# Graph network forward pass with layer normalisation, encoder, aggregation and dense layers

A Trainium2 kernel in raw Bass, and a series of changes to it. Each change is traced through the code, then its result is given.

`schedule` builds one list, `STEPS`, and each engine's block walks it in order, emitting its own part of each step; counting semaphores order the engines against each other. The sync engine loads `x` in tiles of 128 rows into a ring of six, the vector, scalar and Pool engines normalise them, and the matrix engine turns and encodes them in PSUM banks that are reused once `bank_free` says they have been read. Edges are gathered by indirect transfers and become window counts, and the aggregation runs in `NS = 3` passes with a `raw` reload between them. `cnt` is transposed into `a2` by ten DMA flips, eight in pass 0 and two in pass 1; during pass 1 the node degrees are finished and ten `rowsum` steps reduce `cnt` into `csum`. Weights are cut into a high and a low part, and `product` multiplies in three matmuls.

## The inputs

The reference program's inputs, by name, type and shape:

~~~text
x: float32 [1250, 1024]
src: int32 [20000]
dst: int32 [20000]
edge_weight: float32 [20000]
L0_gnn_wenc: float32 [500, 1024]
L0_gnn_benc: float32 [500]
L0_gnn_wdec: float32 [1024, 500]
L0_gnn_bdec: float32 [1024]
L0_gnn_conv_weight: float32 [500, 500]
L0_gnn_lin_weight: float32 [500, 500]
L1_gnn_W: float32 [1024, 1024]
L1_gnn_b: float32 [1024]
~~~

## The kernel

This version passes the check below. Parts that the changes do not touch are left out, as marked.

~~~python
from contextlib import ExitStack
import concourse.bass as bass
from concourse import mybir
ALU = mybir.AluOpType
ACT = mybir.ActivationFunctionType
AX = mybir.AxisListType.X
F32 = mybir.dt.float32
F32R = mybir.dt.float32r
F16 = mybir.dt.float16
BF16 = mybir.dt.bfloat16
I32 = mybir.dt.int32
U32 = mybir.dt.uint32
NODES, D, F, EDGES = 1250, 1024, 500, 20000
P = 128
T = 10
KD = D // P
KF = 4
FP = KF * P
B = 2 * P
NB = 5
S = 500
NS = 3
W = 25
NW = NODES // W
WS = S // W
WC = W * T
SUB = 5
SD = W // SUB
KC = SD * T
ROWS = NODES // SD
EP = 125
RG = ROWS // EP
ALIGN = 16
ROW = 128
HC = EDGES // ALIGN // EP
CH = EDGES // EP
RING = 3
UNITS = 4
STG = 4
XBANKS = 6
LATE = 2
XRING = 6
WPARTS = 3
LAG = 2
SIGS = 4
FIRST = 6
AHEAD = 2
OPEN = 4.0
PAIR = 2
HSCALE = 1024.0
MAGIC = 12582912.0
EPS = 1e-5
KEY, SLO, W1, W2, W3 = range(5)
NODESP = P * T
HK = KD // 2
LEFTS = 4
ZCOLS = 2 * P * NB
PRODUCTS = (
# ... lines 59 to 66 left out
NP = len(PRODUCTS)
FINAL = {out: p for p, (_, _, out) in enumerate(PRODUCTS)}
CHAIN = {p: max([q for q in range(p) if PRODUCTS[q][1] == PRODUCTS[p][1]], default=None) for p in range(NP)}
LEFT_SUMS = {2: ((0, 0), (1, 0), (0, 0)), 4: ((0, 1), (0, 1), (0, 0)), 5: ((0, 0), (1, 1), (0, 0))}
RIGHTS = (
# ... lines 72 to 79 left out
NK = len(RIGHTS) - 2
RIGHT_AT = ((1, 2), (1, 13), (13, 14), (24, 24), (None, 25), (None, 34), (None, 36))
TRADES = ((0, 2), (1, None), (2, 3), (None, 4), (3, None), (4, 5), (None, 6))
def tile_rows(t):
    return min(P, NODES - P * t)
def feat_rows(f):
    return min(P, F - P * f)
def block_cols(b):
    return min(B, NODES - B * b)
def agg_cols(n):
    return min(S, NODES - S * n)
def schedule():
    def turn(b):
        return [("t", b, q) for q in range(KD // 2)]
    def statistics(b):
        return [("stats", 2 * b), ("stats", 2 * b + 1), ("var", 2 * b, 2 * b + 2), ("scale", 2 * b, 2 * b + 2)]
    def norms(b):
        return [("norm", 2 * b), ("norm", 2 * b + 1)]
    def encoder(b):
        return [("e", b, f) for f in range(KF)]
    def mix(*lists):
        return [s for _, _, s in sorted(((j + 0.5) / len(l), i, s) for i, l in enumerate(lists) for j, s in enumerate(l))]
    cut_we = [("cut", "we", k) for k in range(KD)]
    cut_wc = [("cut", "wc", k) for k in range(KF)]
    cut_wl = [("cut", "wl", k) for k in range(KF)]
    opening = [("swl", 0, f) for f in range(KF)]
    t0 = turn(0)
    lo = [("lo", *s) for s in t0]
    steps = statistics(0)[:3] + [("starts",), ("idents",)] + statistics(0)[3:] + norms(0) + statistics(1)[:3] + cut_we[:1]
    steps += t0[:1] + statistics(1)[3:] + cut_we[1:2] + t0[1:2] + lo[:2] + cut_we[2:3] + t0[2:] + cut_we[3:4] + lo[2:]
    steps += cut_we[4:6] + norms(1)[:1] + cut_we[6:] + norms(1)[1:] + [("parts",)]
    dense = encoder(0)[:PAIR] + [("fields",)] + turn(1) + statistics(2) + norms(2) + encoder(0)[PAIR:] + [("edges",)]
    for b in range(1, NB):
        e = encoder(b)
        dense += e[:1] + (turn(b + 1) if b + 1 < NB else [])
        if b == NB - 2:
            dense += [("load", "wc")]
        if b + 2 < NB:
            dense += mix(e[1:], statistics(b + 2) + norms(b + 2))
        elif b + 1 < NB:
            dense += e[1:]
        else:
            dense += e[1:2] + mix(e[2:], cut_wc)
    dense += [("load", "wl")] + [("g", t) for t in range(4)] + mix(cut_wl, [("g", t) for t in range(4, T)]) + opening[:2]
    def due(w):
        return w + OPEN * (NW - w) / NW
    stream = [(0, ("hot", 0)), (0, ("hot", 1))]
    for w in range(NW):
        stream += [(due(w), ("win", w))]
        if w == WS + STG:
            stream += [(due(w), ("raw", 0))]
        if w + 2 < NW:
            stream += [(due(w), ("hot", w + 2))]
    begin = dense.index(("edges",)) + 1
    total, spent, late = sum(s[0] in ("e", "g", "swl") for s in dense[begin:]), 0, []
    for i, s in enumerate(dense + [("end",)]):
        while stream and i >= begin and (stream[0][0] * total <= spent * NW or s[0] == "end"):
            if stream[0][1] == ("hot", 0):
                steps += [("lo", *g) for g in late]
                late = []
            steps += [stream.pop(0)[1]]
# ... lines 141 to 153 left out
    for n in range(NS):
# ... lines 155 to 158 left out
        for k in range(T):
            steps += units[k + AHEAD:k + AHEAD + 1]
            steps += [("sk", n, k)]
            if n == 0:
                steps += [("degree", k)] + ([("flip", k)] if k < T - 2 else [])
            if (n, k) == (1, 0):
                steps += [("degrees",), ("row",), ("flip", T - 2), ("flip", T - 1)]
            if n == 1 and k > 2:
                steps += [("rowsum", sums.pop(0)) for _ in range(1 if k in (4, 6) else 2) if sums]
            if n == NS - 1 and k % 2 and k > 1:
                steps += [("cut", "wd", k // 2 - 1)]
        if n + 1 < NS:
            steps += [("raw", n + 1)] + ([("load", "wd")] if n == 1 else [])
        steps += [("s", n)]
    for t in range(T):
        steps += [("p", t), ("stats1", t), ("roots1", t), ("norm1", t)]
        if t:
            steps += [("h1lo", t - 1)]
    steps += [("h1lo", T - 1), ("load", "w1")]
# ... lines 178 to 204 left out
def build(nc, x, edge_rows, heads_dst, nat_src, nat_dst, nat_w,
          wenc, benc, wdec, wconv, wlin, w1, b1, out):
    adj = nc.dram_tensor("adj_scratch", (P, NW, WC), F32).ap()
    rest = nc.dram_tensor("rest_scratch", (P, T, NODES), F16).ap()
    row = nc.dram_tensor("row_scratch", (T, P), F32).ap()
    kept = nc.dram_tensor("right_scratch", (NK, P, 2, HK, D // 2), F32).ap()
    STEPS = schedule()
    banks_of, before_in_bank, accs, frees, his, last, turns = {}, {}, {}, {}, {}, {}, {}
    def bank_for(g, first, n):
        i = turns.get((first, n), 0)
        turns[first, n] = i + 1
        banks_of[g] = first + i % n
        before_in_bank[g] = last.get(banks_of[g])
        last[banks_of[g]] = g
    dense = (0, XBANKS)
    for s in STEPS:
# ... lines 221 to 233 left out
            for i in range(2):
                bank_for((*s, i), *dense)
        if s[0] in ("t", "e", "g", "z", "s", "p", "o", "edges"):
            parts = {"s": KF, "p": 2}.get(s[0])
            for g in [s] if parts is None else [(*s, i) for i in range(parts)]:
                accs[g] = len(accs)
                if s[0] != "z":
                    frees[g] = len(frees)
                if s[0] in ("t", "g", "s"):
                    his[g] = len(his)
    nth = {(p, b): p * NB + b for p in range(NP) for b in range(NB)}
    sums = {s: i + 1 for i, s in enumerate([s for s in STEPS if s[0] in ("fold", "sum")])}
    mixes = {s[1:]: i + 1 for i, s in enumerate([s for s in STEPS if s[0] == "mix"])}
    made = {p: i for i, (p, _, _) in enumerate(RIGHTS)}
    cuts = {s: i for i, s in enumerate([s for s in STEPS if s[0] == "cut"])}
    with ExitStack() as ctx:
        base = (nc.sbuf_base + 31) // 32 * 32
        def at(name, shape, dt, off):
            n = 1
            for s in shape[1:]:
                n *= s
            assert base + off + n * (2 if dt in (F16, BF16) else 4) <= nc.sbuf_usable_end, name
            return nc.alloc_sbuf_tensor_at(name, shape, dt, offset=base + off)
        def sem(name):
            return ctx.enter_context(nc.semaphore(name))
        top = [0]
        def small(name, shape, dt):
            n = 1
            for s in shape[1:]:
                n *= s
            off = top[0]
            top[0] += (n * (2 if dt in (F16, BF16) else 4) + 31) // 32 * 32
            return at(name, shape, dt, off)
# ... lines 267 to 274 left out
        ident = small("ident", [128, 128], F32)
        ident16 = small("ident16", [128, 128], F16)
        identb = small("identb", [128, 128], BF16)
        lane = small("lane", [128, 128], F32)
        pcol = small("pcol", [128, 1], F32)
        ones = small("ones", [128, 2], F32)
        ones16 = small("ones16", [128, 1], F16)
        benc_c = small("benc_c", [P, KF], F32)
        stats = small("stats", [P, 2, 2, 6], F32)
        mv = small("mv", [P, T, 2], F32)
        std = small("std", [P, T], F32)
        rstd = small("rstd", [P, T], F32)
        nbias = small("nbias", [P, T], F32)
# ... lines 288 to 303 left out
        R_HT = (top[0] + 31) // 32 * 32
        R_C = R_HT + 40000
        R_H0T = R_HT + 4 * KD * ZCOLS + 4 * 8192 + 1024
        R_STG = R_H0T + 32768
        R_RAW = R_STG + 4000 + SIGS * B * 4
        R_G = R_RAW + 20000
        R_OX = R_G + 40960
        R_X = R_OX + (RING * SUB * (256 + 8 * KC) + 31) // 32 * 32
        R_END = R_X + 4 * 4096
# ... lines 313 to 363 left out
            "wl": (at("wl_raw", [P, KF, F], F32, R_H0T + 8000), wl),
            "wd": (at("wd_raw", [P, KF, D], F32, R_C), wd),
        }
        bank = [ctx.enter_context(nc.psum_tensor(f"bank{i}", [128, 512], F32)) for i in range(8)]
        wbank = bank[XBANKS:]
        heads_in = sem("heads_in")
        before_ready = sem("before_ready")
        rows_in = sem("rows_in")
        benc_in = sem("benc_in")
        b1_in = sem("b1_in")
        x_in = [sem(f"x_in{t}") for t in range(T)]
        cut_in = {n: sem(f"{n}_in") for n in ("wc", "wl", "wd")}
        we_in = [sem(f"we_in{i}") for i in range(2)]
# ... lines 377 to 454 left out
        def acc_done(eng, g):
            eng.wait_ge(acc_ready, accs[g] + 1)
        def hi_done(eng, g):
            eng.wait_ge(hi_ready, his[g] + 1)
        def read_done(eng, g):
            if g[0] == "z":
                eng.wait_ge(zs_ready, KD * g[1] + g[2] + 1)
            else:
                eng.wait_ge(bank_free, frees[g] + 1)
        def cut_done(eng, name, k):
            eng.wait_ge(cut_ready[name], k + 1)
        def cut_lo(eng, ops, s):
            raw_w, parts = cut_of[s[1]]
            eng.wait_ge(cut_hi, cuts[s] + 1)
            ops.tensor_tensor(parts[1][:, s[2], :], raw_w[:, s[2], :], parts[0][:, s[2], :].bitcast(F32),
                              ALU.subtract).then_inc(cut_ready[s[1]], 1)
        def loaded(eng, name, k):
            eng.wait_ge(we_in[k * 2 // KD] if name == "we" else cut_in[name], 16)
        def side(b, place):
            t, h = place
            return zs[:, HK * h:HK * (h + 1), P * (2 * b + t):P * (2 * b + t + 1)]
        def slot_of(i):
            return (i + 1) % 2
        def left_free(eng, p, b):
            i = nth[p, b] - LEFTS
            if i >= 0:
                acc_done(eng, ("o", i // NB, i % NB))
        @block.sync
        def _(sp):
            def rows(a, t):
                return a[P * t:P * t + tile_rows(t), :]
            def load_raw(n, done):
                sp.dma_start(raw[:, 0:agg_cols(n) // W, :, :].rearrange("p w s d -> p w (s d)"),
                             adj[:, WS * n:WS * n + agg_cols(n) // W, :]).then_inc(done, 16)
            sp.dma_start(heads_i[:], heads_dst).then_inc(heads_in, 16)
            for t in range(XRING):
                sp.dma_start(h0[t][0:tile_rows(t), :], rows(x, t)).then_inc(x_in[t], 16)
                if t == 3:
                    for i in range(2):
                        ks = slice(KD // 2 * i, KD // 2 * (i + 1))
                        sp.dma_start(cut_of["we"][0][:, ks, :], wenc.rearrange("(k p) f -> p k f", p=P)[:, ks, :]).then_inc(we_in[i], 16)
            sp.dma_start(benc_c[:], benc).then_inc(benc_in, 16)
            for s in STEPS:
# ... lines 498 to 501 left out
                elif s[0] == "general":
                    for i in range(STG):
                        sp.wait_ge(stage_out[i], 16 * len(range(i, NW, STG)))
                    sp.wait_ge(missed_ready, 1)
                    m = sp.value_load(missed[0:1, 0:1], min_val=0, max_val=1)
# ... lines 507 to 525 left out
                elif s[:2] == ("load", "w1"):
                    def fourth(h):
                        return w1[512 * h[0]:512 * (h[0] + 1), 512 * h[1]:512 * (h[1] + 1)].rearrange("(k p) f -> p k f", p=P)
                    def bring(i):
                        _, first, minus = RIGHTS[i]
                        sp.dma_start(whole[slot_of(i)][:], fourth(first)).then_inc(w1_in[i], 16)
                        if minus and minus != "before":
                            sp.dma_start(second[slot_of(i)][:], fourth(minus)).then_inc(w1_in[i], 16)
                    acc_done(sp, ("p", T - 1, 1))
                    for i in range(2):
# ... lines 536 to 548 left out
                elif s[0] == "raw":
# ... lines 550 to 552 left out
                    else:
                        for i in range(STG):
                            sp.wait_ge(stage_out[i], 16 * len(range(i, WS, STG)))
                    load_raw(n, raw_in[n])
                elif s[0] == "row":
                    sp.wait_ge(dis_ready, 1)
                    with nc.allow_non_contiguous_dma("single words"):
                        sp.dma_start(row.rearrange("t p -> p t"), dis[:]).then_inc(row_out, 16)
                    sp.wait_ge(row_out, 16)
                    sp.dma_start(dis_row[:], row.rearrange("t p -> (t p)").unsqueeze(0).broadcast_to([P, NODESP])).then_inc(row_in, 16)
                elif s[0] == "flip":
                    k = s[1]
                    if k == 0:
                        sp.wait_ge(stage_ready, NW)
                        acc_done(sp, ("g", T - 1))
                        sp.wait_ge(blank, 1)
                    sp.wait_ge(loops_in, k + 1)
                    sp.dma_start(a2[:, :, P * k:P * (k + 1)], cnt[:, k, :], transpose=True).then_inc(flipped, 16)
                elif s == ("load", "wd"):
                    sp.wait_ge(rows_summed, T)
                    sp.wait_ge(flipped, 16 * T)
                    sp.dma_start(cut_of["wd"][0][:], wdec.rearrange("(k p) f -> p k f", p=P)).then_inc(cut_in["wd"], 16)
                elif s == ("s", NS - 1):
                    sp.wait_ge(wl_used, NS)
                    for t in range(T):
                        if t == 4:
                            sp.wait_ge(unit_ready, T * NS)
                        if t == T - 1:
                            acc_done(sp, ("s", NS - 1, KF - 1))
                        sp.dma_start(x1[t][0:tile_rows(t), :], rows(x, t)).then_inc(xb_in[t], 16)
                    sp.wait_ge(rows_summed, T)
                    sp.dma_start(b1_bc[:], b1.broadcast_to([P, D])).then_inc(b1_in, 16)
                elif s[0] == "layer1":
                    read_done(sp, ("p", T - 1, 1))
                    sp.wait_ge(rows_summed, T)
                    m = sp.value_load(missed[0:1, 0:1], min_val=0, max_val=1)
                    with sp.If(m != 0):
                        for b in range(NB):
                            if b:
                                sp.wait_ge(rest_used, b)
                            sp.dma_start(a2_rest[:, :, 0:block_cols(b)], rest[:, :, B * b:B * b + block_cols(b)]).then_inc(rest_in, 16)
# ... lines 594 to 604 left out
        def _(pool):
            def iota(o, pattern, first, step):
                nc.gpsimd.iota(o, pattern, base=first, channel_multiplier=step,
                               allow_small_or_imprecise_dtypes=True).then_inc(iotas, 1)
            iota(lane[:], [[1, 128]], 0, 0)
            iota(pcol[:], [[0, 1]], 0, 1)
            iota(firsts[:], [[SD, ROWS]], 0, 0)
            nc.gpsimd.memset(mv[:], 1.0).then_inc(iotas, 1)
            iota(wbase[:], [[-SD * EP, RG]], 0, -SD)
            iota(iota_s[:], [[1, 128]], 0, 0)
            iota(iota_k[:], [[1, WC]], 1, 0)
            nc.gpsimd.memset(epsc[:], EPS).then_inc(iotas, 1)
            nc.gpsimd.memset(ones[:], 1.0).then_inc(iotas, 1)
            nc.gpsimd.memset(ones16[:], 1.0).then_inc(iotas, 1)
            nc.gpsimd.memset(minus_half[:], -0.5).then_inc(iotas, 1)
            pool.wait_ge(iotas, 11)
            nc.gpsimd.memset(hT[0][96:128, KF - 1, :].bitcast(F32), 1.0).then_inc(bias_rows, 1)
            nc.gpsimd.memset(hT[1][96:128, KF - 1, :].bitcast(F32), 0.0).then_inc(bias_rows, 1)
            pool.wait_ge(bias_rows, 2)
            for s in STEPS:
                if s[0] == "starts":
                    pool.wait_ge(starts_ready, 1)
                    for j in range(RG):
                        nc.gpsimd.indirect_dma_start(edges[:, j, :, :].rearrange("p f e -> p (f e)"), None, edge_rows,
                                                     bass.IndirectOffsetOnAxis(ap=start[:, j:j + 1], axis=0)).then_inc(rows_in, 16)
                    nc.gpsimd.memset(cnt[:, :, NODES:NODESP], 0.0).then_inc(blank, 1)
                elif s[0] == "var":
                    t0, t1 = s[1:]
                    pool.wait_ge(var_ready, t0 // 2 + 1)
                    nc.gpsimd.tensor_tensor(std[:, t0:t1], dis[:, t0:t1], minus_half[:, 0:t1 - t0], ALU.pow).then_inc(power_ready, 1)
                elif s[0] == "general":
                    pool.wait_ge(missed_ready, 1)
                    m = pool.value_load(missed[0:1, 0:1], min_val=0, max_val=1)
                    with pool.If(m != 0):
                        pool.wait_ge(stage_ready, NW)
                        nc.gpsimd.memset(dacc[:], 0.0).then_inc(gen_deg, 1)
                        with pool.Fori(0, NW) as w:
                            pool.wait_ge(gen_deg, w + 1)
                            pool.wait_ge(gen_stage, 3 * w + 3)
                            nc.gpsimd.tensor_tensor(dacc[:], dacc[:], stage[:, 1, :], ALU.add).then_inc(gen_deg, 1)
                        pool.wait_ge(gen_deg, NW + 1)
                    pool.wait_ge(stage_ready, NW)
                elif s == ("load", "w1"):
                    acc_done(pool, ("p", T - 1, 1))
                    nc.gpsimd.memset(zs[:, :, NODES:ZCOLS], 0.0).then_inc(pad_ready, 1)
                elif s[0] == "z" and s[2] == 0:
                    b = s[1]
                    m = pool.value_load(missed[0:1, 0:1], min_val=0, max_val=1)
                    with pool.If(m != 0):
                        acc_done(pool, ("z", b - 1, KD - 1) if b else ("p", T - 1, 1))
                        pool.wait_ge(rest_sums, 1)
                        nc.gpsimd.dma_start(a2_rest[:, :, 0:block_cols(b)], rest[:, :, B * b:B * b + block_cols(b)]).then_inc(rest_again, 16)
                        pool.wait_ge(rest_again, 16 * (b + 1))
                    pool.wait_ge(stage_ready, NW)
                elif s[0] == "share":
                    t = s[1]
                    n = tile_rows(t)
                    pool.wait_ge(bt_ready, t + 1)
                    pool.wait_ge(h1_ready, T)
                    nc.gpsimd.tensor_tensor(x1[t][0:n, :], x1[t][0:n, :], bt[0:n, :], ALU.add).then_inc(xo_ready, 1)
        @block.scalar
        def _(act):
            act.wait_ge(iotas, 11)
            nc.scalar.activation(csum[:, 0:1], epsc[:], ACT.Sigmoid)
            for s in STEPS:
                if s[0] == "norm":
                    t = s[1]
                    n = tile_rows(t)
                    act.wait_ge(rstd_ready, t // 2 + 1)
                    nc.scalar.activation(h0[t % XRING][0:n, :], h0[t % XRING][0:n, :], ACT.Relu, bias=nbias[0:n, t:t + 1],
                                         scale=rstd[0:n, t:t + 1]).then_inc(relu_ready, 1)
                elif s[0] == "roots1":
                    t = s[1]
                    n = tile_rows(t)
                    act.wait_ge(mv_ready, T + t + 1)
                    nc.scalar.activation(std[0:n, t:t + 1], mv[0:n, t:t + 1, 1], ACT.Sqrt, bias=epsc[0:n, :]).then_inc(std_ready, 1)
                elif s[0] == "degrees":
                    act.wait_ge(deg_sums, 1)
                    nc.scalar.activation(dsq[:], deg[:], ACT.Sqrt).then_inc(dsq_ready, 1)
                elif s[0] == "cut":
                    raw_w, parts = cut_of[s[1]]
                    loaded(act, s[1], s[2])
                    nc.scalar.copy(parts[0][:, s[2], :], raw_w[:, s[2], :]).then_inc(cut_hi, 1)
                elif s[0] == "t":
                    b, q = s[1:]
# ... lines 690 to 695 left out
                elif s[0] == "e":
# ... lines 697 to 702 left out
                    if b == 0:
                        act.wait_ge(bias_rows, 2)
                    nc.scalar.activation(hT[0][0:m, f, B * b:B * b + n], bank[banks_of[s]][0:m, 0:n], ACT.Sigmoid,
                                         bias=benc_c[0:m, f:f + 1])
                    nc.scalar.activation(sig[0:m, i, 0:n], bank[banks_of[s]][0:m, 0:n], ACT.Sigmoid,
                                         bias=benc_c[0:m, f:f + 1]).then_inc(sig_ready, 1)
                elif s[0] == "g":
                    t = s[1]
# ... lines 711 to 713 left out
                elif s[0] == "parts":
                    act.wait_ge(rows_in, 16 * RG)
                    sf, df, a = [e[:] for e in er[0:3]]
                    nc.scalar.copy(fld[:, W1, :, :], edges[:, :, 2, :].bitcast(F32))
                    nc.scalar.activation(a, edges[:, :, 0, :], ACT.Copy, bias=-(P - 1) / (2.0 * P), scale=1.0 / P)
                    nc.scalar.copy(df, edges[:, :, 1, :])
                    nc.scalar.copy(sf, edges[:, :, 0, :]).then_inc(parts_ready, 1)
                elif s[0] == "edges":
                    act.wait_ge(cap_acc, 1)
# ... lines 723 to 775 left out
                elif s[0] == "norm1":
# ... lines 777 to 779 left out
                    nc.scalar.activation(h1[0][0:n, t, :], x1[t][0:n, :], ACT.Relu, bias=nbias[0:n, t:t + 1],
                                         scale=rstd[0:n, t:t + 1]).then_inc(h1_hi_ready, 1)
                    if t >= 2:
                        act.wait_ge(h1_ready, t - 1)
                    nc.scalar.activation(relu1[0:n, t % 2, :], x1[t][0:n, :], ACT.Relu, bias=nbias[0:n, t:t + 1],
                                         scale=rstd[0:n, t:t + 1]).then_inc(relu_ready, 1)
                elif s[0] == "z":
                    b, f = s[1:]
# ... lines 788 to 790 left out
                elif s[0] == "left":
                    p, b = s[1:]
                    left_free(act, p, b)
                    if p == 3:
                        act.wait_ge(summed, sums["fold", b])
                    elif p in LEFT_SUMS:
                        act.wait_ge(summed, sums["sum", p, b])
                    else:
                        act.wait_ge(zs_ready, KD * (b + 1))
# ... lines 800 to 809 left out
                elif s[0] == "share":
# ... lines 811 to 814 left out
                    if t >= 1:
                        act.wait_ge(xo_ready, t)
                    nc.scalar.activation(bt[0:n, :], b1_bc[0:n, :], ACT.Copy, scale=cb[0:n, t:t + 1]).then_inc(bt_ready, 1)
        @block.vector
        def _(dve):
            chain = [0]
            v = nc.vector
            def link(ins):
                chain[0] += 1
                ins.then_inc(vec, 1)
                dve.wait_ge(vec, chain[0])
            def divide(o, tmp, a, n):
                link(v.tensor_scalar(tmp, a, 1.0 / n, -(n - 1) / (2.0 * n), ALU.mult, ALU.add))
                link(v.tensor_scalar(o, tmp, MAGIC, MAGIC, ALU.add, ALU.subtract))
            def statistics(t, src, n, rows):
                for i in range(2):
                    if n > 1 and i == 0:
                        dve.wait_ge(mv_ready, n - 1)
                    ins = v.bn_stats(stats[0:rows, t % 2, i, :], src[:, 512 * i:512 * (i + 1)])
                link(ins)
                v.bn_aggr(mv[0:rows, t, :], stats[0:rows, t % 2, :, :].rearrange("p a b -> p (a b)")).then_inc(mv_ready, 1)
            def norm1(t):
                n = tile_rows(t)
                dve.wait_ge(mv_ready, T + t + 1)
                dve.wait_ge(std_ready, t + 1)
                r, m = rstd[0:n, t:t + 1], nbias[0:n, t:t + 1]
                link(v.reciprocal(r, std[0:n, t:t + 1]))
                link(v.tensor_tensor(r, r, dis_s[0:n, t:t + 1], ALU.mult))
                v.scalar_tensor_tensor(m, mv[0:n, t, 0:1], -1.0, r, ALU.mult, ALU.mult).then_inc(rstd_ready, 1)
            dve.wait_ge(iotas, 2)
            v.tensor_scalar(ident[:], lane[:], pcol[:], None, ALU.is_equal).then_inc(idents, 1)
            dve.wait_ge(iotas, 4)
            dve.wait_ge(heads_in, 16)
            link(v.tensor_copy(heads[:], heads_i[:]))
            for c in range(HC):
                ins = v.tensor_scalar(before[:, c, :], firsts[:], heads[:, c:c + 1], None, ALU.is_gt)
            ins.then_inc(before_ready, 1)
            for s in STEPS:
                if s[0] == "stats":
                    t = s[1]
                    n = tile_rows(t)
                    dve.wait_ge(x_in[t], 16)
                    statistics(t, h0[t % XRING][0:n, :], t, n)
                elif s[0] == "starts":
                    dve.wait_ge(starts_acc, 1)
                    link(v.tensor_scalar(start_f[:], wbank[1][0:EP, 2 * ROWS + 2:2 * ROWS + 2 + RG], -1.0, 0.0, ALU.add, ALU.max))
                    v.tensor_copy(start[:], start_f[:]).then_inc(starts_ready, 1)
                elif s[0] == "idents":
                    dve.wait_ge(iotas, 11)
                    v.tensor_scalar(ident16[:], lane[:], pcol[:], None, ALU.is_equal)
                    v.tensor_scalar(identb[:], lane[:], pcol[:], None, ALU.is_equal).then_inc(idents, 1)
                elif s[0] == "var":
                    t0, t1 = s[1:]
                    dve.wait_ge(iotas, 11)
                    dve.wait_ge(mv_ready, t1)
                    v.tensor_scalar(dis[:, t0:t1], mv[:, t0:t1, 1], EPS, None, ALU.add).then_inc(var_ready, 1)
                elif s[0] == "scale":
                    t0, t1 = s[1:]
                    y, q, var = std[:, t0:t1], dsq[:, t0:t1], dis[:, t0:t1]
                    dve.wait_ge(power_ready, t0 // 2 + 1)
                    link(v.scalar_tensor_tensor(q, y, -0.5, y, ALU.mult, ALU.mult))
                    link(v.tensor_tensor(q, q, var, ALU.mult))
                    link(v.scalar_tensor_tensor(rstd[:, t0:t1], q, 1.5, y, ALU.add, ALU.mult))
                    v.scalar_tensor_tensor(nbias[:, t0:t1], mv[:, t0:t1, 0], -1.0, rstd[:, t0:t1], ALU.mult, ALU.mult).then_inc(rstd_ready, 1)
                elif s[0] == "cut":
                    cut_lo(dve, v, s)
# ... lines 881 to 896 left out
                elif s == ("lo", "edges"):
                    s = s[1:]
                    acc_done(dve, s)
                    v.tensor_copy(wq[:, :, 2, :], bank[banks_of[s]][:, 0:ROWS].unsqueeze(2).broadcast_to([128, ROWS, 2])).then_inc(bank_free, 1)
                    dve.wait_ge(cols_ready, 1)
                    v.tensor_scalar(missed[:], wbank[0][0:1, 2 * ROWS:2 * ROWS + 1], float(EDGES), None, ALU.is_lt).then_inc(missed_ready, 1)
                elif s[0] == "hot":
                    w = s[1]
# ... lines 905 to 940 left out
                elif s[0] == "general":
                    dve.wait_ge(missed_ready, 1)
                    m = dve.value_load(missed[0:1, 0:1], min_val=0, max_val=1)
                    with dve.If(m != 0):
# ... lines 945 to 947 left out
                        def glink(ins):
                            n[0] += 1
                            ins.then_inc(gen_fields, 1)
                            dve.wait_ge(gen_fields, n[0])
# ... lines 952 to 965 left out
                        def keyed(m_, rel, hi_, width):
                            v.tensor_scalar(a, rel, 0.0, None, ALU.is_ge).then_inc(gen_fields, 1)
                            dve.wait_ge(gen_fields, m_ + 1)
                            v.scalar_tensor_tensor(a, rel, float(width), a, ALU.is_lt, ALU.mult).then_inc(gen_fields, 1)
                            dve.wait_ge(gen_fields, m_ + 2)
                            v.scalar_tensor_tensor(d_, hi_, float(width), rel, ALU.mult, ALU.add).then_inc(gen_fields, 1)
                            dve.wait_ge(gen_fields, m_ + 3)
                            v.scalar_tensor_tensor(key, d_, 1.0, a, ALU.add, ALU.mult).then_inc(gen_fields, 1)
# ... lines 974 to 997 left out
                        with dve.Fori(0, NW) as w:
# ... lines 999 to 1010 left out
                            dve.wait_ge(gen_rest, w * 2 + 1)
                            v.tensor_tensor(rest16[1][:], wbank[0][:, 0:WC], rest16[0][:], ALU.subtract).then_inc(gen_rest, 1)
                            dve.wait_ge(gen_out, w * 16 + NW * 16 + 16)
                        dve.wait_ge(gen_used, 2 * NW * CH + 1)
# ... lines 1015 to 1039 left out
                elif s[0] == "degrees":
# ... lines 1041 to 1045 left out
                    dve.wait_ge(deg_parts, T)
                    v.tensor_scalar(deg[:], deg[:], 1.0, None, ALU.add).then_inc(deg_sums, 1)
                    dve.wait_ge(dsq_ready, 1)
                    link(v.reciprocal(dis[:], dsq[:]))
# ... lines 1050 to 1073 left out
                    dve.wait_ge(h1_hi_ready, t + 1)
                    v.tensor_tensor(h1[1][0:n, t, :], relu1[0:n, t % 2, :], h1[0][0:n, t, :], ALU.subtract).then_inc(h1_ready, 1)
                elif s[0] == "rowsum":
                    k = s[1]
                    dve.wait_ge(row_in, 16)
                    dve.wait_ge(loops_in, k + 1)
                    if k:
                        dve.wait_ge(rows_summed, k)
                    v.scalar_tensor_tensor(weighted[:], cnt[:, k, 0:NODES], 1.0, dis_row[:, 0:NODES], ALU.mult, ALU.mult,
                                           accum_out=csum[:, k:k + 1]).then_inc(rows_summed, 1)
                elif s[0] == "bias":
                    dve.wait_ge(rows_summed, T)
                    m = dve.value_load(missed[0:1, 0:1], min_val=0, max_val=1)
                    with dve.If(m != 0):
# ... lines 1088 to 1100 left out
                elif s[0] == "sum":
                    p, b = s[1:]
                    place, one, other = LEFT_SUMS[p]
                    dve.wait_ge(summed, sums[s] - 1)
                    v.tensor_tensor(side(b, place), side(b, one), side(b, other), ALU.subtract).then_inc(summed, 1)
                elif s[0] == "mix":
# ... lines 1107 to 1143 left out
        def _(pe):
            def take(g):
                if before_in_bank[g] is not None:
                    read_done(pe, before_in_bank[g])
                elif banks_of[g] >= XBANKS:
                    pe.wait_ge(stage_ready, NW)
                return bank[banks_of[g]]
            def product(o, lhs, rhs, first, last):
                pe.matmul(o, lhs[0], rhs[0], start=first, stop=False, skip_group_check=True)
                pe.matmul(o, lhs[0], rhs[1], start=False, stop=False, skip_group_check=True)
                return pe.matmul(o, lhs[1], rhs[0], start=False, stop=last, skip_group_check=True)
            def layer1_z(o, b, f, tiles, parts):
                c = block_cols(b)
                for k in tiles:
# ... lines 1158 to 1169 left out
                return ins
            def layer1(parts):
                for s in STEPS[STEPS.index(("layer1",)) + 1:]:
                    if s[0] == "bias":
                        if len(parts) > 1:
# ... lines 1175 to 1177 left out
                            for b in range(NB):
                                pe.wait_ge(rest_in, 16 * (b + 1))
                                for k in range(T):
                                    n = tile_rows(k)
                                    for t in range(2 * b, 2 * b + 2):
                                        ins = pe.matmul(o[0:tile_rows(t), 2 * t:2 * t + 2],
                                                        a2_rest[0:n, k, P * (t - 2 * b):P * (t - 2 * b) + tile_rows(t)],
                                                        dis16[0:n, k, :], start=(b == 0 and k == 0 and t == 0), stop=(k == T - 1),
                                                        skip_group_check=True)
                                ins.then_inc(rest_used if b < NB - 1 else rest_sums, 1)
                            pe.wait_ge(cb_ready, 1)
                    elif s[0] == "z":
# ... lines 1190 to 1201 left out
                    elif s[0] == "o":
# ... lines 1203 to 1216 left out
                                          CHAIN[p] is None and k == 0, k == HK - 1)
                        ins.then_inc(acc_ready, 1)
            pe.wait_ge(iotas, 11)
            pe.wait_ge(before_ready, 1)
            for j in range(RG):
                for c in range(HC):
                    ins = pe.matmul(wbank[1][0:EP, 2 * ROWS + 2 + j:2 * ROWS + 3 + j], before[:, c, EP * j:EP * (j + 1)], ones16[0:EP, :],
                                    start=(j == 0 and c == 0), stop=(c == HC - 1), skip_group_check=True)
            ins.then_inc(starts_acc, 1)
            for s in STEPS:
                if s[0] == "edges":
                    pe.wait_ge(fields_ready, 1)
                    for i, (o, c) in enumerate(((wbank[0], 0), (wbank[0], ROWS), (wbank[1], 0), (wbank[1], ROWS), (take(s), 0))):
                        for j in range(RG):
                            ins = pe.matmul(o[:, c + EP * j:c + EP * (j + 1)], fld[:, i, j, :], identb[0:EP, 0:EP],
                                            start=(c == 0 and j == 0), stop=True, skip_group_check=True)
                        if i == 3:
                            ins.then_inc(fields_turned, 1)
                    ins.then_inc(acc_ready, 1)
# ... lines 1236 to 1296 left out
                        def pair(k, first):
                            pe.wait_ge(gen_pair, k + 1)
                            key, o = gen_key[:], wbank[0]
                            pe.matmul(o[:, 0:WC], gen_src[0][:], key, start=first, stop=False, skip_group_check=True)
                            for part in gen_src[1:]:
                                ins = pe.matmul(o[:, WC:2 * WC], part[:], key, start=False, stop=False, skip_group_check=True)
                            ins.then_inc(gen_used, 1)
                        def counted(k, first):
                            pe.wait_ge(gen_pair, k + NW * CH + 1)
                            pe.matmul(wbank[0][:, 0:WC], gen_src[0][:], gen_key[:], start=first, stop=False,
                                      skip_group_check=True).then_inc(gen_used, 1)
# ... lines 1308 to 1365 left out
def kernel(**inputs):
# ... lines 1367 to 1370 left out
    def rows(v, pad):
        v = np.concatenate([v, np.full(ROW + ALIGN, pad, v.dtype)]).view(np.int32)
        return np.lib.stride_tricks.sliding_window_view(v, ROW)[0:EDGES + ALIGN:ALIGN]
    def natural(v):
        return np.ascontiguousarray(v.reshape(EP, CH))
    def padded(v):
        return np.ascontiguousarray(np.concatenate([v, np.zeros((FP - len(v), *v.shape[1:]), v.dtype)]))
# ... lines 1378 to 1389 left out
    args = [nc.dram_tensor(n, v.shape, mybir.dt.from_np(v.dtype), kind="ExternalInput").ap() for n, v in arrays.items()]
    out = nc.dram_tensor("out", (NODES, D), F32, kind="ExternalOutput").ap()
# ... lines 1392 to 1395 left out
~~~

## The check

Each version is built for the chip and then run in the instruction-level simulator with its race detector on. The run must end, and the outputs must be finite and agree with the reference within bounds. A version can fail by a data race (a PSUM bank conflict among them), a semaphore race, a deadlock, NaN or inf, wrong values, a read of memory that it has not written, or a refusal by the build. The simulator fills memory that was never written with NaN and refuses most reads of bytes that still belong to an earlier tile.

## Change 1, to the kernel above

This one passes the check and is taken as given; a later change starts from it.

~~~diff
--- before.py
+++ after.py
@@ -162,13 +162,13 @@
             if n == 0:
                 steps += [("degree", k)] + ([("flip", k)] if k < T - 2 else [])
             if (n, k) == (1, 0):
-                steps += [("degrees",), ("row",), ("flip", T - 2), ("flip", T - 1)]
+                steps += [("degrees",), ("row",), ("flip", T - 2), ("flip", T - 1), ("load", "wd")]
             if n == 1 and k > 2:
-                steps += [("rowsum", sums.pop(0)) for _ in range(1 if k in (4, 6) else 2) if sums]
-            if n == NS - 1 and k % 2 and k > 1:
-                steps += [("cut", "wd", k // 2 - 1)]
+                steps += [("rowsum", sums.pop(0)) for _ in range(2 - k % 2)]
+            if n == NS - 1 and k % 2 == 0 and k // 2 < KF:
+                steps += [("cut", "wd", k // 2)]
         if n + 1 < NS:
-            steps += [("raw", n + 1)] + ([("load", "wd")] if n == 1 else [])
+            steps += [("raw", n + 1)]
         steps += [("s", n)]
     for t in range(T):
         steps += [("p", t), ("stats1", t), ("roots1", t), ("norm1", t)]
~~~

## Change 2, to the kernel above

~~~diff
--- before.py
+++ after.py
@@ -1077,8 +1077,6 @@
                     k = s[1]
                     dve.wait_ge(row_in, 16)
                     dve.wait_ge(loops_in, k + 1)
-                    if k:
-                        dve.wait_ge(rows_summed, k)
                     v.scalar_tensor_tensor(weighted[:], cnt[:, k, 0:NODES], 1.0, dis_row[:, 0:NODES], ALU.mult, ALU.mult,
                                            accum_out=csum[:, k:k + 1]).then_inc(rows_summed, 1)
                 elif s[0] == "bias":
~~~

The change removes the wait on `rows_summed` that each `rowsum` step after the first made on the vector engine before its own instruction. Two things are to be checked: whether successive writes of the shared `weighted` buffer are ordered without that semaphore, and whether a wait for `rows_summed` at `T` still guarantees that all columns of `csum` have been written.

Each `rowsum` step issues one `v.scalar_tensor_tensor(weighted[:], cnt[:, k, 0:NODES], ...)`, so all ten steps write the same 1,250 elements of `weighted`. The waits left in front are `row_in` at 16 and `loops_in` at `k + 1`; neither counts a finished row sum. At `k = 3` of pass 1 the schedule places two of them back to back, for columns 0 and 1. The Trainium skill's VectorE page says that the flush between vector operations is not a data-visibility fence, and that an operation that is not held starts earlier still. The second write of `weighted` is therefore not ordered behind the first.

The step's result goes to `accum_out=csum[:, k:k + 1]`, a separate column each, so no sum is taken from these scratch writes; the race detector's rule is broken all the same.

Each step adds 1 to `rows_summed` on its own completion, and the ten steps give ten increments. A wait for `T = 10` still needs every column of `csum`. The run ends in a race on `weighted`.

Verdict: it fails with a data race.

Result: the version failed with a data race.

~~~text
RaceCondition: Single-core race (core 0)
WRITE(weighted_146) without proper synchronization with prior op WRITE(weighted_146) which is DVE instruction #347, but this WRITE is only synchronized with DVE instructions through #343.
Prior Instruction I-2495 : DVE TensorScalarPtr wait:S[loops_in]>=1 out=[dt.float16@weighted_146_set:[[1250, 128], [1, 1250]], dt.float32@csum_75_set:[[10, 128], [1, 1]]] in=[dt.float16@cnt_87_set:[[12800, 128], [1, 1250]], 1, dt.float32@dis_row_54_set:[[1280, 128], [1, 1250]]] op0=AluOpType.mult reverse0=False op1=AluOpType.mult reverse1=False apply_transpose=False is_tensor_scalar_addr=False is_scalar_tensor_tensor=True is_tensor_tensor_scan=False negate_second_output=False  update:S[rows_summed]++1
[cut]
~~~

## Change 3, to the kernel above

~~~diff
--- before.py
+++ after.py
@@ -580,11 +580,9 @@
                         if t == T - 1:
                             acc_done(sp, ("s", NS - 1, KF - 1))
                         sp.dma_start(x1[t][0:tile_rows(t), :], rows(x, t)).then_inc(xb_in[t], 16)
-                    sp.wait_ge(rows_summed, T)
                     sp.dma_start(b1_bc[:], b1.broadcast_to([P, D])).then_inc(b1_in, 16)
                 elif s[0] == "layer1":
                     read_done(sp, ("p", T - 1, 1))
-                    sp.wait_ge(rows_summed, T)
                     m = sp.value_load(missed[0:1, 0:1], min_val=0, max_val=1)
                     with sp.If(m != 0):
                         for b in range(NB):
~~~

The change deletes two `rows_summed` waits from the sync engine, one before the `b1_bc` load and one at `layer1` before `missed` is read. Two things are to be checked: whether an earlier wait in `sp`'s own order already covers all `T` row sums before `b1_bc` is written, and whether the `a2_rest` load at `layer1` still follows every access to the bytes it overwrites.

`STEPS` holds `("load", "wd")` at the end of pass 1, and `sp` walks the list in order. That step still begins with `sp.wait_ge(rows_summed, T)`. Each of the ten `rowsum` instructions adds 1 to `rows_summed` on completion, so the wait passes at 10, with every read of `cnt` and `dis_row` and every write of `weighted` and `csum` that they make done. The `b1_bc` load belongs to `("s", NS - 1)`, the end of pass 2, later in the same list. The Trainium skill's DMA page says that a semaphore wait is made on the issuing sequencer before dispatch, so `sp` cannot issue this load until it has passed the earlier wait. The deleted line asked for a count already seen.

At `layer1` the step keeps `read_done(sp, ("p", T - 1, 1))`, and the `p` steps are appended after the loop over passes. The deleted wait covered only the row sums, which the `wd` step has already covered on the same sequencer. The other accesses keep their own waits, so the `a2_rest` load is ordered exactly as in the version it starts from.

Verdict: it passes the check.

Result: the version passed the check.

## Change 4, on top of change 1

~~~diff
--- before.py
+++ after.py
@@ -569,7 +569,7 @@
                     sp.wait_ge(loops_in, k + 1)
                     sp.dma_start(a2[:, :, P * k:P * (k + 1)], cnt[:, k, :], transpose=True).then_inc(flipped, 16)
                 elif s == ("load", "wd"):
-                    sp.wait_ge(rows_summed, T)
+                    sp.wait_ge(deg_sums, 1)
                     sp.wait_ge(flipped, 16 * T)
                     sp.dma_start(cut_of["wd"][0][:], wdec.rearrange("(k p) f -> p k f", p=P)).then_inc(cut_in["wd"], 16)
                 elif s == ("s", NS - 1):
~~~

The change makes the `wd` load, issued early in pass 1, wait for `deg_sums` in place of `rows_summed` at `T`, keeping its wait on `flipped`. Two things are to be checked: whether `wd_raw` at `R_C` shares no bytes with `cnt` or other operands of `rowsum` steps still to run, and whether later `sp` transfers that relied on the removed wait are ordered by another one.

The load already follows `("flip", T - 1)` at `(1, 0)`, while the first row sum stands at `k = 3`. `deg_sums` receives its one increment inside `degrees`, also at `(1, 0)`, and `flipped` reaches 160 when ten transposes that wait on `loops_in` have finished. Neither count includes a row sum, so the load may start before row sum 0 has run.

`wd_raw` writes 4 × 1024 × 4 = 16,384 bytes from `R_C`, on the bytes of `cnt`: that is why the load waits for the flips, which read `cnt`. With `cnt` taken to start at `R_C` (its allocation is not printed), its block 0 is the first 2,560 of them. Row sum 0 waits for `row_in` at 16 and `loops_in` at 1; neither these nor the later steps' `rows_summed` waits count the `wd` transfer, whose semaphore is `cut_in["wd"]`. The vector engine can therefore read `cnt[:, 0, 0:NODES]` with the weights landing there.

Of the later transfers, the `b1_bc` load and `layer1` each keep their own `sp.wait_ge(rows_summed, T)`, so those two do not lean on the removed line. The first place decides: `cnt` is read in a race with the `wd` load.

Verdict: it fails with a data race.

Result: the version failed with a data race.

~~~text
RaceCondition: Single-core race (core 0)
READ(cnt_87) without proper synchronization with prior op WRITE(wd_raw_178) that updates wd_in to 16, but this READ only waited on wd_in >= 0. The prior op is SDMA packets on HWDGE queue of SP (qSPDynamicHW) engines 0,1,2,3,4,5,6,7,8,9,10,11,12,13,14,15 (#80 on engine 0).
Prior Instruction I-367 :  SP DMACopy wait:S[flipped]>=160 out=[dt.float32@wd_raw_178_set:[[4096, 128], [1024, 4], [1, 1024]]] in=[dt.float32@wdec_set:[[1024, 128], [131072, 4], [1, 1024]]] queue=qSPDynamicHW mode=Copy oob_is_err=True cce_op=AluOpType.bypass single_packet=False ant_dge_precooked=True  update:S[wd_in]+=16
[cut]
~~~
